# A change to a kernel

A Trainium2 kernel in raw Bass. Each change is traced through the code before it is run; then its result is given, and at the end why.

## The inputs

From the reference program:

~~~python
kernel_name = 'mk_lm_tower_d1_tok_ids1024_r4_2f111e'
~~~

The reference program's inputs, by name, type and shape:

~~~text
x: int32 [64, 256]
L0_tok_tok_emb: float32 [8000, 256]
L0_tok_pos_emb: float32 [512, 256]
L0_tok_wq: float32 [128, 256]
L0_tok_bq: float32 [128]
L0_tok_wk: float32 [128, 256]
L0_tok_bk: float32 [128]
L0_tok_wv: float32 [128, 256]
L0_tok_bv: float32 [128]
L0_tok_wo: float32 [256, 256]
L0_tok_bo: float32 [256]
L0_tok_gamma: float32 [256]
L0_tok_beta: float32 [256]
L0_attn_Wq: float32 [256, 256]
L0_attn_bq: float32 [256]
L0_attn_Wk: float32 [256, 256]
L0_attn_bk: float32 [256]
L0_attn_Wv: float32 [256, 256]
L0_attn_bv: float32 [256]
L0_attn_Wo: float32 [256, 256]
L0_attn_bo: float32 [256]
L0_ffn_router_w: float32 [32, 256]
L0_ffn_router_b: float32 [32]
L0_ffn_weights1: float32 [32, 256, 64]
L0_ffn_bias1: float32 [32, 64]
L0_ffn_weights2: float32 [32, 64, 256]
L0_ffn_bias2: float32 [32, 256]
~~~

## The kernel

This version passes the check below. Parts that the changes do not touch are left out, as marked.

~~~python
from contextlib import ExitStack
import concourse.bass as bass
from concourse import mybir
F32 = mybir.dt.float32
BF16 = mybir.dt.bfloat16
I32 = mybir.dt.int32
ALU = mybir.AluOpType
ACT = mybir.ActivationFunctionType
AX = mybir.AxisListType
P = 128
NS, T = 64, 256
D = 256
DK = 128
NH, DH = 16, 16
E, HID = 32, 64
EPS = 1e-5
TT = T // P
CC = D // P
NTOK = NS * T
NTILE = NTOK // P
MTILES = NTILE + E
PARTS = 6
QPART = (0, 1, 2, 0, 1, 0)
KPART = (0, 0, 0, 1, 1, 2)
MASKED = -1e30
SLOTS = NH
AHEAD = (("ids", 0), ("gather", 3), ("embed", 6), ("embed_turn", 7), ("tok_qkv", 8), ("tok_scores", 9),
         ("tok_softmax", 10), ("tok_turn", 11), ("tok_mix", 12), ("tok_out", 13), ("stats1", 14), ("rstd1", 15),
         ("norm1", 16), ("affine", 17), ("stats2", 18), ("rstd2", 19), ("norm2", 20), ("norm_turn", 20),
         ("project_qk", 21), ("project_v", 22), ("split", 22), ("stack", 23), ("residual", 24))
BEHIND = (("recip", 1), ("take_mix", 2), ("recip_turn", 3), ("scale_mix", 4), ("out2", 6), ("stats3", 7), ("rstd3", 8), ("norm3", 9),
          ("router_turn", 10), ("logits", 11), ("choose", 12), ("rank", 13), ("place", 14))
class Seq:
    def __init__(self, n, par, pair):
        self.n, self.par, self.pair = n, par, pair
def seq_at(pair, k):
    if isinstance(pair, int):
        n = 2 * pair + k
        return Seq(n, n % 2, n // 2) if 0 <= n < NS else None
    return Seq(2 * pair + k, k % 2, pair + k // 2)
def later(s, k=1):
    return not isinstance(s.n, int) or s.n >= k
def iteration(ops, pair, k):
    here, before = seq_at(pair, k), seq_at(pair, k - 1)
    ahead = (seq_at(pair, k + 2), seq_at(pair, k + 1))
    def call(name, *args):
        if name in ops and args[0] is not None:
            ops[name](*args)
# ... lines 49 to 60 left out
def run_iterations(eng, ops):
    for it in range(-2, 3):
        iteration(ops, 0, it)
    last = (NS - 4) // 2
    with eng.Fori(1, last) as pair:
        iteration(ops, pair, 1)
        iteration(ops, pair, 2)
    for it in range(2 * last + 1, NS + 1):
        iteration(ops, 0, it)
def build(nc, a):
    slopes = [float((2.0 ** -0.5) * (2.0 ** -0.5) ** i) for i in range(NH)]
    out = a["out"]
    hidden = nc.dram_tensor("hidden_dram", (NTOK, D), F32)
    LIST = (E + 2) * NTOK
    lists = nc.dram_tensor("lists_dram", (LIST, 1), I32)
    with ExitStack() as ctx:
        def sb(name, shape, dt=F32):
            return ctx.enter_context(nc.sbuf_tensor(name, shape, dt))
        def sem(name):
            return ctx.enter_context(nc.semaphore(name))
# ... lines 81 to 95 left out
        w1 = sb("w1", [P, E, CC * HID + 1])
        w2 = sb("w2", [HID + 1, E, D])
        ident = sb("ident", [P, P])
        minus_half = sb("minus_half", [P, TT])
        rel = sb("rel", [P, 3 * P])
        alibi = sb("alibi", [P, NH, 3 * P])
        tri = sb("tri", [P, P], BF16)
        ones = sb("ones", [P, P], BF16)
# ... lines 104 to 107 left out
        ids = [sb(f"ids{i}", [P, TT], I32) for i in range(2)]
# ... lines 109 to 115 left out
        pT1 = sb("pT1", [P, TT, T])
        headT = sb("headT", [P, T])
        h0 = sb("h0", [P, TT, D])
        bn = [sb(f"bn{i}", [P, TT, 6]) for i in range(3)]
        mv = [sb(f"mv{i}", [P, TT, 2]) for i in range(3)]
        ve = [sb(f"ve{i}", [P, TT]) for i in range(3)]
        rstd = [sb(f"rstd{i}", [P, TT]) for i in range(3)]
        xhat = sb("xhat", [P, TT, D])
        xg = sb("xg", [P, TT, D])
        h1 = sb("h1", [P, TT, D])
        h1b = [sb(f"h1b{i}", [P, TT, D]) for i in range(2)]
        xn = sb("xn", [P, TT, D])
# ... lines 128 to 138 left out
        rsums = sb("rsums", [P, TT, NH])
        rexp = sb("rexp", [P, TT, D])
        yT, ynT = sb("yT", [P, 2, T]), sb("ynT", [P, 2, T])
        h2 = [sb(f"h2{i}", [P, TT, D]) for i in range(2)]
        xf = sb("xf", [P, TT, D])
        xfT = sb("xfT", [P, CC, T])
        lg, eq, onehot_f = (sb(n, [P, TT, E]) for n in ("lg", "eq", "onehot_f"))
# ... lines 146 to 155 left out
        cum = sb("cum", [E, 1])
        ones_col = sb("ones_col", [E, 1])
        table = sb("table", [1, 2, MTILES], I32)
        NB = 4
        eoid = sb("eoid", [P, 2 * NB], I32)
        eid = [eoid[:, i:i + 1] for i in range(NB)]
        oid = [eoid[:, NB + i:NB + i + 1] for i in range(NB)]
        spare, at = alibi[:].rearrange("p h k -> p (h k)"), [0]
        def in_alibi(width, rows=P):
            at[0] += width
            return spare[0:rows, at[0] - width:at[0]]
        he = [in_alibi(D) for _ in range(NB)]
        oe = [in_alibi(D) for _ in range(NB)]
        xe = [in_alibi(D) for _ in range(2)]
        xeT = [in_alibi(D).rearrange("p (c t) -> p c t", c=CC) for _ in range(2)]
        w1e = [in_alibi(CC * HID + 1) for _ in range(2)]
        hT = [in_alibi(P, HID + 1) for _ in range(2)]
        ebn = [in_alibi(6) for _ in range(NB)]
        emv = [in_alibi(2) for _ in range(NB)]
        eve = [in_alibi(1) for _ in range(NB)]
        ers = [in_alibi(1) for _ in range(NB)]
        below = in_alibi(NTILE, E)
        passed = in_alibi(MTILES, E)
        tab_f = in_alibi(4 * MTILES, 1).rearrange("p (n t) -> p n t", n=4)
        wo_a = xhat[:]
        row_bias = xg[:]
        bv_rep = rexp[:].rearrange("p t (a k) -> p (t a) k", a=2)
        sentinel = h2[0][:, 0, :].bitcast(I32)
        def bank(name):
            return ctx.enter_context(nc.psum_tensor(name, [P, 512], F32))
        ps_s = [bank("ps_s0"), bank("ps_s1")]
        ps_t = [bank("ps_t0"), bank("ps_t1")]
        ps_y = bank("ps_y")
        ps_a, ps_b = bank("ps_a"), bank("ps_b")
        ps_c = bank("ps_c")
# ... lines 191 to 194 left out
        dve_const = sem("dve_const")
# ... lines 196 to 202 left out
        ve_ready = [sem(f"ve_ready{i}") for i in range(3)]
        rstd_ready = [sem(f"rstd_ready{i}") for i in range(3)]
# ... lines 205 to 224 left out
        xhat_ready, xn_ready = sem("xhat_ready"), sem("xn_ready")
# ... lines 226 to 228 left out
        rsums_ready, ynT_ready, h2_ready, xf_ready = (sem(n) for n in ("rsums_ready", "ynT_ready", "h2_ready", "xf_ready"))
# ... lines 230 to 234 left out
        he_in = [sem(f"he_in{i}") for i in range(NB)]
        oe_out = [sem(f"oe_out{i}") for i in range(NB)]
        he_clear = sem("he_clear")
        e_bn, e_mv, e_ve, e_rs, e_xe = (sem(n) for n in ("e_bn", "e_mv", "e_ve", "e_rs", "e_xe"))
        e_xeT, e_xeTs, e_w1, e_h, e_hs, e_y, e_o, e_oid = (sem(n) for n in ("e_xeT", "e_xeTs", "e_w1", "e_h", "e_hs", "e_y", "e_o", "e_oid"))
        passed_sp, passed_pool, passed_dve = sem("passed_sp"), sem("passed_pool"), sem("passed_dve")
        def wait_alone(eng, passed_waits, semaphore, value):
            eng.wait_ge(semaphore, value)
            eng.sem_inc(passed_waits, 1)
        row = lambda v: v.rearrange("(a n) -> a n", a=1)
        LOADS = [
# ... lines 246 to 258 left out
        EXPERT_LOADS = [(w1[:, :, c * HID:(c + 1) * HID], a["w1"][:, c * P:(c + 1) * P, :].rearrange("e p m -> p e m"))
# ... lines 260 to 262 left out
        ALL_LOADED = 16 * len(LOADS)
        EXPERTS_LOADED = 16 * len(EXPERT_LOADS)
        POOL_CONST = 19
        DVE_CONST = NH + 6
        block = ctx.enter_context(nc.Block())
        @block.sync
        def _(sp):
            for dst, src in LOADS:
                sp.dma_start(dst, src).then_inc(loaded, 16)
            sp.wait_ge(pool_const, POOL_CONST)
            for dst, src in EXPERT_LOADS:
                sp.dma_start(dst, src, allow_slow_non_contiguous=True).then_inc(experts_loaded, 16)
            for i in range(LIST // (P * 256)):
                sp.dma_start(lists[i * P * 256:(i + 1) * P * 256, :].rearrange("(p n) a -> p (n a)", p=P),
                             sentinel).then_inc(lists_clear, 16)
            def load_ids(s):
                sp.wait_ge(pool_const, POOL_CONST)
                if later(s, 2):
                    sp.wait_ge(rows_in[s.par], 32 * s.pair)
                sp.dma_start(ids[s.par][:], a["ids"][bass.ds(s.n, 1), :, :].rearrange("a p t -> (a p) t")
                             ).then_inc(ids_in[s.par], 16)
            def stack(s):
                sp.wait_ge(pool_const, POOL_CONST)
                wait_alone(sp, passed_sp, part1_ready, 2 * s.n + 2)
                wait_alone(sp, passed_sp, part3_ready, 2 * s.n + 2)
                if later(s, 2):
                    sp.wait_ge(scores_done, NH * (s.n - 1))
                for b in range(PARTS):
                    for dst, src, which in ((qst, part[0], QPART), (kst, part[1], KPART)):
                        sp.dma_start(dst[s.par][DH * b:DH * (b + 1), :, :], src[:, which[b], :, :]
                                     ).then_inc(stacked[s.par], 16)
            def store_h2(s):
                sp.wait_ge(pool_const, POOL_CONST)
                sp.wait_ge(h2_ready, s.n + 1)
                sp.dma_start(hidden[bass.ds(s.n * T, T), :].rearrange("(t p) c -> p t c", p=P), h2[s.par][:]
                             ).then_inc(h2_out[s.par], 16)
            run_iterations(sp, dict(ids=load_ids, stack=stack, stats3=store_h2))
            sp.wait_ge(tab_dve, 4)
            for i in range(2):
                sp.wait_ge(placed[i], 32 * (NS // 2))
                sp.wait_ge(h2_out[i], 16 * (NS // 2))
            def load_tile(i, b):
                at = sp.value_load(table[0:1, 1, bass.ds(i, 1)], min_val=0, max_val=LIST - P)
                sp.dma_start(eid[b], lists[bass.ds(at, P), :]).then_inc(eid_in[b], 16)
            for i in range(5):
                if i >= NB:
                    sp.wait_ge(he_in[i % NB], 16)
                    sp.wait_ge(e_oid, i - NB + 1)
                load_tile(i, i % NB)
            with sp.Fori(0, MTILES // NB - 2) as r:
                for u in range(NB):
                    b = (u + 5) % NB
                    sp.wait_ge(pool_const, POOL_CONST)
                    sp.wait_ge(e_oid, NB * r + u + 2)
                    sp.wait_ge(he_in[b], 16 * (r + (u + 5) // NB))
                    load_tile(NB * r + u + 5, b)
            for i in range(MTILES - 2 * NB + 5, MTILES):
                sp.wait_ge(he_in[i % NB], 16 * (i // NB))
                sp.wait_ge(e_oid, i - NB + 1)
                load_tile(i, i % NB)
        @block.gpsimd
        def _(pool):
            g = nc.gpsimd
# ... lines 326 to 362 left out
            def embed(s):
# ... lines 364 to 366 left out
                if later(s):
                    pool.wait_ge(h0_ready, s.n)
                g.tensor_tensor(xb[:], x[s.par][:], tok_bias[:], ALU.add).then_inc(xb_ready, 1)
            def rstd_of(i):
                def f(s):
                    wait_alone(pool, passed_pool, mv_ready[i], s.n + 1)
                    g.tensor_scalar(ve[i][:], mv[i][:, :, 1], EPS, None, ALU.add).then_inc(ve_ready[i], 1)
                    pool.wait_ge(ve_ready[i], s.n + 1)
                    g.tensor_tensor(rstd[i][:], ve[i][:], minus_half[:], ALU.pow).then_inc(rstd_ready[i], 1)
                return f
            def affine(s):
                pool.wait_ge(xhat_ready, s.n + 1)
                g.tensor_tensor(xg[:], xhat[:], gamma[:], ALU.mult).then_inc(xg_ready, 1)
                pool.wait_ge(xg_ready, s.n + 1)
                if later(s):
                    pool.wait_ge(xn_ready, s.n)
                    pool.wait_ge(h1b_ready, s.n)
                g.tensor_tensor(h1[:], xg[:], beta[:], ALU.add).then_inc(h1_ready, 1)
            def residual(s):
                pool.wait_ge(h1_ready, s.n + 1)
                if later(s, 2):
                    pool.wait_ge(h2_ready, s.n - 1)
                g.tensor_tensor(h1b[s.par][:], h1[:], attn_bias[:], ALU.add).then_inc(h1b_ready, 1)
# ... lines 390 to 403 left out
            def rank(s):
                pool.wait_ge(rank_done, s.n + 1)
                g.tensor_tensor(acc[:], acc[:], onehot[:, 0, :], ALU.add).then_inc(acc_half, 1)
                pool.wait_ge(acc_half, s.n + 1)
                g.tensor_tensor(acc[:], acc[:], onehot[:, 1, :], ALU.add).then_inc(acc_ready, 1)
            def place(s):
# ... lines 410 to 414 left out
                for t in range(TT):
                    g.indirect_dma_start(out=lists[:, :], out_offset=bass.IndirectOffsetOnAxis(ap=place_i[s.par][:, t:t + 1], axis=0),
                                         in_=number[s.par][:, t:t + 1], in_offset=None).then_inc(placed[s.par], 16)
            run_iterations(pool, dict(gather=gather, embed=embed, rstd1=rstd_of(0), rstd2=rstd_of(1), rstd3=rstd_of(2), affine=affine,
                                      residual=residual, split=split, recip=recip, rank=rank, place=place))
            def fetch(i, b, turn, first=False):
                if first:
                    pool.wait_ge(he_clear, NB)
                else:
                    pool.wait_ge(e_o, i - NB + 1)
                wait_alone(pool, passed_pool, eid_in[b], 16 * (turn + 1))
                g.indirect_dma_start(out=he[b], out_offset=None, in_=hidden[:, :],
                                     in_offset=bass.IndirectOffsetOnAxis(ap=eid[b], axis=0),
                                     bounds_check=NTOK - 1, oob_is_err=False).then_inc(he_in[b], 16)
            def e_rstd(i, b):
                wait_alone(pool, passed_pool, e_mv, i + 1)
                g.tensor_scalar(eve[b], emv[b][:, 1:2], EPS, None, ALU.add).then_inc(e_ve, 1)
                pool.wait_ge(e_ve, i + 1)
                g.tensor_tensor(ers[b], eve[b], minus_half[:, 0:1], ALU.pow).then_inc(e_rs, 1)
            def send(i, b):
                wait_alone(pool, passed_pool, e_o, i + 1)
                g.indirect_dma_start(out=out, out_offset=bass.IndirectOffsetOnAxis(ap=oid[b], axis=0),
                                     in_=oe[b], in_offset=None, bounds_check=NTOK - 1, oob_is_err=False).then_inc(oe_out[b], 16)
            for i in range(3):
                fetch(i, i, 0, True)
            e_rstd(0, 0)
            e_rstd(1, 1)
            fetch(3, 3, 0, True)
            e_rstd(2, 2)
            send(0, 0)
            with pool.Fori(0, MTILES // NB - 1) as r:
                for u in range(NB):
                    fetch(NB * r + u + 4, u, r + 1)
                    e_rstd(NB * r + u + 3, (u + 3) % NB)
                    send(NB * r + u + 1, (u + 1) % NB)
            e_rstd(MTILES - 1, NB - 1)
            for i in range(MTILES - 3, MTILES):
                send(i, i % NB)
            for b in range(NB):
                pool.wait_ge(oe_out[b], 16 * (MTILES // NB))
        @block.scalar
        def _(act):
# ... lines 457 to 459 left out
            def embed_turn(s):
                act.wait_ge(xT_done, s.n + 1)
                if later(s):
                    act.wait_ge(v_done, s.n)
                s_.activation(xT[:].rearrange("p c t -> p (c t)"), ps_a[:], ACT.Copy).then_inc(xT_ready, 1)
            def tok_qkv(s):
                act.wait_ge(qk_done, s.n + 1)
                if later(s):
                    act.wait_ge(s1_done, s.n)
                s_.activation(qkT[:, 0, :], ps_b[:, 0:T], ACT.Identity, bias=bq_scaled[:, 0:1], scale=DK ** -0.5).then_inc(q_ready, 1)
# ... lines 470 to 478 left out
            def tok_turn(s):
                act.wait_ge(pT1_done, s.n + 1)
                if later(s):
                    act.wait_ge(head_done, s.n)
                s_.activation(pT1[:].rearrange("p c t -> p (c t)"), ps_a[:], ACT.Copy).then_inc(pT1_ready, 1)
            def norm_turn(s):
                act.wait_ge(xnT_done, s.n + 1)
                if later(s):
                    act.wait_ge(V_done, s.n)
                s_.activation(xnT[:].rearrange("p c t -> p (c t)"), ps_b[:], ACT.Copy).then_inc(xnT_ready, 1)
            def project_qk(s):
                for i, (done, ps) in enumerate(((Q_done, ps_a), (K_done, ps_b))):
                    act.wait_ge(done, s.n + 1)
                    if later(s):
                        act.wait_ge(stacked[1 - s.par], 192 * (s.pair + s.par))
                        act.wait_ge(part3_ready, 2 * s.n)
                    for gr in range(2):
                        last = s_.activation(part[i][:, 0, gr, :], ps[:, gr * T:(gr + 1) * T], ACT.Identity,
                                             bias=bqk2[:, i, gr:gr + 1])
                    last.then_inc(part1_ready, 1)
# ... lines 499 to 522 left out
            def take_mix(s):
                act.wait_ge(mix_done, NH * s.n + NH)
                if later(s):
                    act.wait_ge(ynT_ready, s.n)
                s_.activation(yT[:].rearrange("p g t -> p (g t)"), ps_y[:], ACT.Copy).then_inc(yT_ready, 1)
            def router_turn(s):
                act.wait_ge(xfT_done, s.n + 1)
                if later(s):
                    act.wait_ge(logits_done, s.n)
                s_.activation(xfT[:].rearrange("p c t -> p (c t)"), ps_c[:], ACT.Copy).then_inc(xfT_ready, 1)
# ... lines 533 to 535 left out
            act.wait_ge(tab_dve, 4)
            act.wait_ge(experts_loaded, EXPERTS_LOADED)
            def turned(i, b):
                act.wait_ge(e_xeT, i + 1)
                if not isinstance(i, int) or i >= 2:
                    act.wait_ge(e_h, i - 1)
                s_.activation(xeT[b][:].rearrange("p c t -> p (c t)"), ps_s[b][:, 0:D], ACT.Copy).then_inc(e_xeTs, 1)
                e = act.value_load(table[0:1, 0, bass.ds(i, 1)], min_val=0, max_val=E - 1)
                s_.activation(w1e[b][:, None, :], w1[:, bass.ds(e, 1), :], ACT.Copy).then_inc(e_w1, 1)
            def hidden_relu(i, b):
                act.wait_ge(e_h, i + 1)
                if not isinstance(i, int) or i >= 2:
                    act.wait_ge(e_y, i - 1)
                act.wait_ge(e_w1, i + 1)
                s_.activation(hT[b][0:HID, :], ps_t[b][0:HID, 0:P], ACT.Relu, bias=w1e[b][0:HID, CC * HID:]).then_inc(e_hs, 1)
            def step(i, b):
                turned(i + 1, 1 - b)
                hidden_relu(i, b)
# ... lines 554 to 562 left out
        def _(dve):
            v = nc.vector
            dve.wait_ge(loaded, ALL_LOADED)
            dve.wait_ge(pool_const, POOL_CONST)
            for h in range(NH):
                v.tensor_scalar(alibi[:, h, :], rel[:], slopes[h], 4.0, ALU.mult, ALU.mult).then_inc(dve_const, 1)
            v.tensor_tensor(wo[:], wo_a[:, 0, :], wo_a[:, 1, :], ALU.add).then_inc(dve_const, 1)
            v.tensor_scalar(bq_scaled[:], bqk[:, 0:1], DK ** -0.5, None, ALU.mult).then_inc(dve_const, 1)
            for i, col in enumerate((bv1[:, 0:1], bv2[:, 0:1], bv2[:, 1:2])):
                v.tensor_copy(bv_rep[:, i, :], col.to_broadcast([P, P]))
# ... lines 573 to 594 left out
            def tok_softmax(s):
                dve.wait_ge(s1_done, s.n + 1)
                if later(s):
                    dve.wait_ge(p1_ready, s.n)
                v.tensor_reduce(nmax1[:], ps_b[:].rearrange("p (t k) -> p t k", t=TT), AX.X, ALU.max, negate=True).then_inc(nmax1_ready, 1)
            def tok_turn(s):
                dve.wait_ge(p1_ready, s.n + 1)
                v.reciprocal(rsum1[:], sum1[:]).then_inc(rsum1_ready, 1)
            def tok_mix(s):
                dve.wait_ge(head_done, s.n + 1)
                if later(s):
                    dve.wait_ge(out1_done, s.n)
                v.tensor_copy(headT[:], ps_b[:, 0:T]).then_inc(head_ready, 1)
# ... lines 608 to 614 left out
                last.then_inc(h0_ready, 1)
            def stats(i, src, s):
                for t in range(TT):
                    last = v.bn_stats(bn[i][:, t, :], src[:, t, :])
                last.then_inc(bn_ready[i], 1)
                wait_alone(dve, passed_dve, bn_ready[i], s.n + 1)
                for t in range(TT):
                    last = v.bn_aggr(mv[i][:, t, :], bn[i][:, t, :])
                last.then_inc(mv_ready[i], 1)
            def normalize(i, dst, src):
                for t in range(TT):
                    last = v.tensor_scalar(dst[:, t, :], src[:, t, :], mv[i][:, t, 0:1], rstd[i][:, t:t + 1], ALU.subtract, ALU.mult)
                return last
            def stats1(s):
                dve.wait_ge(h0_ready, s.n + 1)
                if later(s):
                    dve.wait_ge(rstd_ready[0], s.n)
                stats(0, h0, s)
            def norm1(s):
                dve.wait_ge(rstd_ready[0], s.n + 1)
                if later(s):
                    dve.wait_ge(xg_ready, s.n)
                normalize(0, xhat, h0).then_inc(xhat_ready, 1)
            def stats2(s):
                dve.wait_ge(h1_ready, s.n + 1)
                stats(1, h1, s)
            def norm2(s):
                dve.wait_ge(rstd_ready[1], s.n + 1)
                if later(s):
                    dve.wait_ge(xnT_done, s.n)
                normalize(1, xn, h1).then_inc(xn_ready, 1)
            def project_qk(s):
                for i, ps in enumerate((ps_a, ps_b)):
                    dve.wait_ge(part1_ready, 2 * s.n + i + 1)
                    if later(s):
                        dve.wait_ge(part3_ready, 2 * s.n)
                    for gr in range(2):
                        last = v.scalar_tensor_tensor(out=rest[i][:, gr, :], in0=ps[:, gr * T:(gr + 1) * T],
                                                      scalar=bqk2[:, i, gr:gr + 1], in1=part[i][:, 0, gr, :],
                                                      op0=ALU.add, op1=ALU.subtract)
                    last.then_inc(rest_ready, 1)
# ... lines 656 to 672 left out
            def recip(s):
                dve.wait_ge(pr_ready, NH * s.n + NH)
                if later(s):
                    dve.wait_ge(rexp_ready, s.n)
                v.reciprocal(rsums[:], sums[s.par][:]).then_inc(rsums_ready, 1)
# ... lines 678 to 683 left out
            def stats3(s):
                dve.wait_ge(out2_done, s.n + 1)
                dve.wait_ge(h1b_ready, s.n + 1)
                if later(s, 2):
                    dve.wait_ge(h2_out[s.par], 16 * s.pair)
                v.tensor_tensor(h2[s.par][:].rearrange("p t c -> p (t c)"), ps_c[:], h1b[s.par][:].rearrange("p t c -> p (t c)"),
                                ALU.add).then_inc(h2_ready, 1)
                dve.wait_ge(h2_ready, s.n + 1)
                stats(2, h2[s.par], s)
            def norm3(s):
                dve.wait_ge(rstd_ready[2], s.n + 1)
                if later(s):
                    dve.wait_ge(xfT_done, s.n)
                normalize(2, xf, h2[s.par]).then_inc(xf_ready, 1)
            def choose(s):
                dve.wait_ge(logits_done, s.n + 1)
                wide = [P, TT, E]
                v.tensor_tensor(lg[:].rearrange("p t e -> p (t e)"), ps_c[:, 0:TT * E], router_b[:].rearrange("p t e -> p (t e)"),
                                ALU.add).then_inc(route, 1)
                dve.wait_ge(route, 5 * s.n + 1)
                v.tensor_reduce(top[:], lg[:], AX.X, ALU.max).then_inc(route, 1)
                dve.wait_ge(route, 5 * s.n + 2)
                v.tensor_tensor(eq[:], lg[:], top[:, :, None].to_broadcast(wide), ALU.is_equal).then_inc(route, 1)
                dve.wait_ge(route, 5 * s.n + 3)
                v.tensor_tensor(onehot_f[:], eq[:], rev[:], ALU.mult).then_inc(route, 1)
                dve.wait_ge(route, 5 * s.n + 4)
                v.tensor_reduce(best[:], onehot_f[:], AX.X, ALU.max).then_inc(route, 1)
                dve.wait_ge(route, 5 * s.n + 5)
                if later(s):
                    dve.wait_ge(acc_ready, s.n)
                v.tensor_tensor(onehot[:], rev[:], best[:, :, None].to_broadcast(wide), ALU.is_equal).then_inc(onehot_ready, 1)
# ... lines 715 to 748 left out
            dve.wait_ge(route, 5 * NS + 3)
            v.tensor_tensor(tab_f[:, 3, :], tab_f[:, 0, :], tab_f[:, 2, :], ALU.subtract).then_inc(route, 1)
            dve.wait_ge(route, 5 * NS + 4)
            v.tensor_copy(table[:, 0, :], tab_f[:, 1, :])
            v.tensor_scalar(table[:, 1, :], tab_f[:, 3, :], float(P), None, ALU.mult).then_inc(tab_dve, 1)
            def e_norm(i, b, turn):
                dve.wait_ge(he_in[b], 16 * (turn + 1))
                if not isinstance(i, int) or i >= NB:
                    dve.wait_ge(oe_out[b], 16 * turn)
                v.tensor_copy(oid[b], eid[b]).then_inc(e_oid, 1)
                v.bn_stats(ebn[b], he[b]).then_inc(e_bn, 1)
                wait_alone(dve, passed_dve, e_bn, i + 1)
                v.bn_aggr(emv[b], ebn[b]).then_inc(e_mv, 1)
            def e_scale(i, b, b2):
                dve.wait_ge(e_rs, i + 1)
                if not isinstance(i, int) or i >= 2:
                    dve.wait_ge(e_xeT, i - 1)
                v.tensor_scalar(xe[b2], he[b], emv[b][:, 0:1], ers[b][:, 0:1], ALU.subtract, ALU.mult).then_inc(e_xe, 1)
            def e_out(i, b, b2):
                dve.wait_ge(e_y, i + 1)
                v.scalar_tensor_tensor(out=oe[b], in0=(ps_a, ps_b)[b2][:, 0:D], scalar=0.0, in1=he[b],
                                       op0=ALU.max, op1=ALU.add).then_inc(e_o, 1)
            e_norm(0, 0, 0)
            e_norm(1, 1, 0)
            e_scale(0, 0, 0)
            e_scale(1, 1, 1)
            e_norm(2, 2, 0)
            e_out(0, 0, 0)
            with dve.Fori(0, MTILES // NB - 1) as r:
                for u in range(NB):
                    e_norm(NB * r + u + 3, (u + 3) % NB, r + (u + 3) // NB)
                    e_scale(NB * r + u + 2, (u + 2) % NB, u % 2)
                    e_out(NB * r + u + 1, (u + 1) % NB, (u + 1) % 2)
            e_norm(MTILES - 1, NB - 1, MTILES // NB - 1)
            e_scale(MTILES - 2, NB - 2, 0)
            e_out(MTILES - 3, 1, 1)
            e_scale(MTILES - 1, NB - 1, 1)
            e_out(MTILES - 2, 2, 0)
            e_out(MTILES - 1, 3, 1)
        @block.tensor
        def _(pe):
            m = nc.tensor
# ... lines 791 to 796 left out
            def turn_tokens(dst, src):
                for c in range(CC):
                    for t in range(TT):
                        last = m.transpose(dst[:, c * T + t * P:c * T + (t + 1) * P], src[:, t, c * P:(c + 1) * P], ident[:])
                return last
            def by_channel(dst, w, xt):
                for c in range(CC):
                    last = m.matmul(dst, w[c], xt[:, c, :], start=(c == 0), stop=(c == CC - 1))
                return last
# ... lines 806 to 811 left out
            def embed_turn(s):
                pe.wait_ge(x_ready, s.n + 1)
                if later(s):
                    pe.wait_ge(vpad_ready, s.n)
                turn_tokens(ps_a, x[s.par]).then_inc(xT_done, 1)
# ... lines 817 to 829 left out
            def tok_turn(s):
                pe.wait_ge(p1_ready, s.n + 1)
                pe.wait_ge(v_ready, s.n + 1)
                turn_tokens(ps_a, p1).then_inc(pT1_done, 1)
            def tok_mix(s):
                pe.wait_ge(pT1_ready, s.n + 1)
                by_channel(ps_b[:, 0:T], [v1[:, t, :] for t in range(TT)], pT1).then_inc(head_done, 1)
            def tok_out(s):
                pe.wait_ge(head_ready, s.n + 1)
                for t in range(TT):
                    last = m.matmul(ps_a[:, t * D:(t + 1) * D], headT[:, t * P:(t + 1) * P], wo[:], start=True, stop=True)
                last.then_inc(out1_done, 1)
            def norm_turn(s):
                pe.wait_ge(xn_ready, s.n + 1)
                turn_tokens(ps_b, xn).then_inc(xnT_done, 1)
            def project_qk(s):
                pe.wait_ge(xnT_ready, s.n + 1)
                pe.wait_ge(h0_ready, s.n + 1)
                for gr in range(2):
                    last = by_channel(ps_a[:, gr * T:(gr + 1) * T], [wq2[:, c, gr * P:(gr + 1) * P] for c in range(CC)], xnT)
                last.then_inc(Q_done, 1)
                for gr in range(2):
                    last = by_channel(ps_b[:, gr * T:(gr + 1) * T], [wk2[:, c, gr * P:(gr + 1) * P] for c in range(CC)], xnT)
                last.then_inc(K_done, 1)
            def project_v(s):
                pe.wait_ge(rest_ready, 2 * s.n + 1)
                by_token(ps_a, xnT, wv2, D).then_inc(V_done, 1)
# ... lines 857 to 884 left out
            def recip_turn(s):
                pe.wait_ge(rexp_ready, s.n + 1)
                if later(s):
                    pe.wait_ge(place_step, 2 * s.n)
                turn_tokens(ps_c, rexp).then_inc(rT_done, 1)
            def out2(s):
                pe.wait_ge(ynT_ready, s.n + 1)
                by_token(ps_c, ynT, wo2, D).then_inc(out2_done, 1)
            def router_turn(s):
                pe.wait_ge(xf_ready, s.n + 1)
                turn_tokens(ps_c, xf).then_inc(xfT_done, 1)
            def logits(s):
                pe.wait_ge(xfT_ready, s.n + 1)
                by_token(ps_c, xfT, router, E).then_inc(logits_done, 1)
# ... lines 899 to 924 left out
            def e_turn(i, b):
                pe.wait_ge(e_xe, i + 1)
                if not isinstance(i, int) or i >= 2:
                    pe.wait_ge(e_xeTs, i - 1)
                for c in range(CC):
                    last = m.transpose(ps_s[b][:, c * P:(c + 1) * P], xe[b][:, c * P:(c + 1) * P], ident[:])
                last.then_inc(e_xeT, 1)
            def e_hidden(i, b):
                pe.wait_ge(e_xeTs, i + 1)
                pe.wait_ge(e_w1, i + 1)
                if not isinstance(i, int) or i >= 2:
                    pe.wait_ge(e_hs, i - 1)
                for c in range(CC):
                    last = m.matmul(ps_t[b][0:HID, 0:P], w1e[b][:, c * HID:(c + 1) * HID], xeT[b][:, c, :], start=(c == 0), stop=(c == CC - 1))
                last.then_inc(e_h, 1)
            def e_output(i, b):
                e = pe.value_load(table[0:1, 0, bass.ds(i, 1)], min_val=0, max_val=E - 1)
                pe.wait_ge(e_hs, i + 1)
                if not isinstance(i, int) or i >= 2:
                    pe.wait_ge(e_o, i - 1)
                m.matmul((ps_a, ps_b)[b][:, 0:D], hT[b][:], w2[:, bass.ds(e, 1), :], start=True, stop=True).then_inc(e_y, 1)
            def step(i, b):
                e_turn(i + 1, 1 - b)
                e_output(i, b)
                e_hidden(i + 1, 1 - b)
            e_turn(0, 0)
            e_hidden(0, 0)
            step(0, 0)
            step(1, 1)
            with pe.Fori(1, MTILES // 2 - 1) as r:
                step(2 * r, 0)
                step(2 * r + 1, 1)
            step(MTILES - 2, 0)
            e_output(MTILES - 1, 1)
def kernel(**inputs):
    import numpy as np
    import concourse.bacc as bacc
    from concourse.bass_utils import run_bass_kernel_spmd
    i = {k: np.asarray(v) for k, v in inputs.items()}
    tok, attn, ffn = (lambda n: i["L0_tok_" + n]), (lambda n: i["L0_attn_" + n]), (lambda n: i["L0_ffn_" + n])
    half = NH // 2
    def head_cols(w):
        return w.reshape(-1, half, 2, DH).transpose(0, 2, 3, 1).reshape(-1, D)
    arrays = {
        "ids": i["x"].reshape(NS, TT, P).transpose(0, 2, 1),
        "tok_emb": tok("tok_emb"), "pos_emb": tok("pos_emb"),
        "wqT": tok("wq").T, "wkT": tok("wk").T, "wvT": tok("wv").T, "woT": tok("wo").T,
        "bq": tok("bq")[:, None], "bk": tok("bk")[:, None], "bv": tok("bv")[:, None], "bo": tok("bo"),
        "gamma": tok("gamma"), "beta": tok("beta"),
        "wq2T": head_cols(attn("Wq").T), "wk2T": head_cols(attn("Wk").T), "wv2T": attn("Wv").T, "wo2T": attn("Wo").T,
        "bq2": head_cols(attn("bq")).reshape(2, P).T, "bk2": head_cols(attn("bk")).reshape(2, P).T,
        "bv2": attn("bv").reshape(2, P).T, "bo2": attn("bo"),
        "routerT": ffn("router_w").T, "router_b": ffn("router_b"),
        "w1": ffn("weights1"), "b1T": ffn("bias1").T, "w2": ffn("weights2"), "b2": ffn("bias2"),
    }
    arrays = {k: np.ascontiguousarray(v) for k, v in arrays.items()}
    nc = bacc.Bacc("TRN2", target_bir_lowering=False, num_devices=1)
    args = {k: nc.dram_tensor(f"in_{k}_dram", v.shape, mybir.dt.from_np(v.dtype), kind="ExternalInput").ap()
            for k, v in arrays.items()}
    args["out"] = nc.dram_tensor("out_dram", (NTOK, D), F32, kind="ExternalOutput").ap()
    build(nc, args)
    r = run_bass_kernel_spmd(nc, [{f"in_{k}_dram": v for k, v in arrays.items()}], core_ids=[0])
    return r.results[0]["out_dram"].reshape(NS, T, D)
~~~

## The check

Each version is built for the chip and then run in the instruction-level simulator with its race detector on. The run must end, and the outputs must be finite and agree with the reference within bounds. A version can fail by a data race, a semaphore race, a deadlock, NaN or inf, wrong values, a read of memory that it has not written, or a refusal by the build. The simulator fills memory that was never written with NaN and refuses most reads of bytes that still belong to an earlier tile.

## Change 1, to the kernel above

~~~diff
--- before.py
+++ after.py
@@ -23,6 +23,7 @@
 QPART = (0, 1, 2, 0, 1, 0)
 KPART = (0, 0, 0, 1, 1, 2)
 MASKED = -1e30
+ROW = D + 2
 SLOTS = NH
 AHEAD = (("ids", 0), ("gather", 3), ("embed", 6), ("embed_turn", 7), ("tok_qkv", 8), ("tok_scores", 9),
          ("tok_softmax", 10), ("tok_turn", 11), ("tok_mix", 12), ("tok_out", 13), ("stats1", 14), ("rstd1", 15),
@@ -70,7 +71,7 @@
 def build(nc, a):
     slopes = [float((2.0 ** -0.5) * (2.0 ** -0.5) ** i) for i in range(NH)]
     out = a["out"]
-    hidden = nc.dram_tensor("hidden_dram", (NTOK, D), F32)
+    hidden = nc.dram_tensor("hidden_dram", (NTOK, ROW), F32)
     LIST = (E + 2) * NTOK
     lists = nc.dram_tensor("lists_dram", (LIST, 1), I32)
     with ExitStack() as ctx:
@@ -97,7 +98,6 @@
         w2 = sb("w2", [HID + 1, E, D])
         ident = sb("ident", [P, P])
         minus_half = sb("minus_half", [P, TT])
-        rel = sb("rel", [P, 3 * P])
         alibi = sb("alibi", [P, NH, 3 * P])
         tri = sb("tri", [P, P], BF16)
         ones = sb("ones", [P, P], BF16)
@@ -117,9 +117,9 @@
         headT = sb("headT", [P, T])
         h0 = sb("h0", [P, TT, D])
         bn = [sb(f"bn{i}", [P, TT, 6]) for i in range(3)]
-        mv = [sb(f"mv{i}", [P, TT, 2]) for i in range(3)]
+        mv = [sb(f"mv{i}", [P, TT, 2]) for i in range(2)]
         ve = [sb(f"ve{i}", [P, TT]) for i in range(3)]
-        rstd = [sb(f"rstd{i}", [P, TT]) for i in range(3)]
+        rstd = [sb(f"rstd{i}", [P, TT]) for i in range(2)]
         xhat = sb("xhat", [P, TT, D])
         xg = sb("xg", [P, TT, D])
         h1 = sb("h1", [P, TT, D])
@@ -139,7 +139,7 @@
         rsums = sb("rsums", [P, TT, NH])
         rexp = sb("rexp", [P, TT, D])
         yT, ynT = sb("yT", [P, 2, T]), sb("ynT", [P, 2, T])
-        h2 = [sb(f"h2{i}", [P, TT, D]) for i in range(2)]
+        h2 = [sb(f"h2{i}", [P, TT, ROW]) for i in range(2)]
         xf = sb("xf", [P, TT, D])
         xfT = sb("xfT", [P, CC, T])
         lg, eq, onehot_f = (sb(n, [P, TT, E]) for n in ("lg", "eq", "onehot_f"))
@@ -156,7 +156,7 @@
         cum = sb("cum", [E, 1])
         ones_col = sb("ones_col", [E, 1])
         table = sb("table", [1, 2, MTILES], I32)
-        NB = 4
+        NB = 8
         eoid = sb("eoid", [P, 2 * NB], I32)
         eid = [eoid[:, i:i + 1] for i in range(NB)]
         oid = [eoid[:, NB + i:NB + i + 1] for i in range(NB)]
@@ -164,23 +164,20 @@
         def in_alibi(width, rows=P):
             at[0] += width
             return spare[0:rows, at[0] - width:at[0]]
-        he = [in_alibi(D) for _ in range(NB)]
-        oe = [in_alibi(D) for _ in range(NB)]
+        he = [in_alibi(ROW) for _ in range(NB)]
         xe = [in_alibi(D) for _ in range(2)]
         xeT = [in_alibi(D).rearrange("p (c t) -> p c t", c=CC) for _ in range(2)]
         w1e = [in_alibi(CC * HID + 1) for _ in range(2)]
         hT = [in_alibi(P, HID + 1) for _ in range(2)]
-        ebn = [in_alibi(6) for _ in range(NB)]
-        emv = [in_alibi(2) for _ in range(NB)]
-        eve = [in_alibi(1) for _ in range(NB)]
-        ers = [in_alibi(1) for _ in range(NB)]
         below = in_alibi(NTILE, E)
         passed = in_alibi(MTILES, E)
         tab_f = in_alibi(4 * MTILES, 1).rearrange("p (n t) -> p n t", n=4)
+        oe = [t[:, i, :] for t in (h0, h1b[0], h1b[1], xn) for i in range(TT)]
         wo_a = xhat[:]
         row_bias = xg[:]
         bv_rep = rexp[:].rearrange("p t (a k) -> p (t a) k", a=2)
-        sentinel = h2[0][:, 0, :].bitcast(I32)
+        sentinel = h2[0][:, 0, 0:D].bitcast(I32)
+        rel = pT1[:].rearrange("p t k -> p (t k)")[:, 0:3 * P]
         def bank(name):
             return ctx.enter_context(nc.psum_tensor(name, [P, 512], F32))
         ps_s = [bank("ps_s0"), bank("ps_s1")]
@@ -235,8 +232,12 @@
         he_in = [sem(f"he_in{i}") for i in range(NB)]
         oe_out = [sem(f"oe_out{i}") for i in range(NB)]
         he_clear = sem("he_clear")
-        e_bn, e_mv, e_ve, e_rs, e_xe = (sem(n) for n in ("e_bn", "e_mv", "e_ve", "e_rs", "e_xe"))
+        e_xe = sem("e_xe")
         e_xeT, e_xeTs, e_w1, e_h, e_hs, e_y, e_o, e_oid = (sem(n) for n in ("e_xeT", "e_xeTs", "e_w1", "e_h", "e_hs", "e_y", "e_o", "e_oid"))
+        def moments(i, s):
+            if i == 2:
+                return h2[s.par][:, :, D:ROW], h2[s.par][:, :, D + 1]
+            return mv[i][:], rstd[i][:]
         passed_sp, passed_pool, passed_dve = sem("passed_sp"), sem("passed_pool"), sem("passed_dve")
         def wait_alone(eng, passed_waits, semaphore, value):
             eng.wait_ge(semaphore, value)
@@ -293,10 +294,10 @@
                                      ).then_inc(stacked[s.par], 16)
             def store_h2(s):
                 sp.wait_ge(pool_const, POOL_CONST)
-                sp.wait_ge(h2_ready, s.n + 1)
+                sp.wait_ge(rstd_ready[2], s.n + 1)
                 sp.dma_start(hidden[bass.ds(s.n * T, T), :].rearrange("(t p) c -> p t c", p=P), h2[s.par][:]
                              ).then_inc(h2_out[s.par], 16)
-            run_iterations(sp, dict(ids=load_ids, stack=stack, stats3=store_h2))
+            run_iterations(sp, dict(ids=load_ids, stack=stack, norm3=store_h2))
             sp.wait_ge(tab_dve, 4)
             for i in range(2):
                 sp.wait_ge(placed[i], 32 * (NS // 2))
@@ -304,22 +305,14 @@
             def load_tile(i, b):
                 at = sp.value_load(table[0:1, 1, bass.ds(i, 1)], min_val=0, max_val=LIST - P)
                 sp.dma_start(eid[b], lists[bass.ds(at, P), :]).then_inc(eid_in[b], 16)
-            for i in range(5):
-                if i >= NB:
-                    sp.wait_ge(he_in[i % NB], 16)
-                    sp.wait_ge(e_oid, i - NB + 1)
-                load_tile(i, i % NB)
-            with sp.Fori(0, MTILES // NB - 2) as r:
-                for u in range(NB):
-                    b = (u + 5) % NB
+            for b in range(NB):
+                load_tile(b, b)
+            with sp.Fori(0, MTILES // NB - 1) as r:
+                for b in range(NB):
                     sp.wait_ge(pool_const, POOL_CONST)
-                    sp.wait_ge(e_oid, NB * r + u + 2)
-                    sp.wait_ge(he_in[b], 16 * (r + (u + 5) // NB))
-                    load_tile(NB * r + u + 5, b)
-            for i in range(MTILES - 2 * NB + 5, MTILES):
-                sp.wait_ge(he_in[i % NB], 16 * (i // NB))
-                sp.wait_ge(e_oid, i - NB + 1)
-                load_tile(i, i % NB)
+                    sp.wait_ge(e_oid, NB * r + b + 1)
+                    sp.wait_ge(he_in[b], 16 * (r + 1))
+                    load_tile(NB * r + b + NB, b)
         @block.gpsimd
         def _(pool):
             g = nc.gpsimd
@@ -370,9 +363,9 @@
             def rstd_of(i):
                 def f(s):
                     wait_alone(pool, passed_pool, mv_ready[i], s.n + 1)
-                    g.tensor_scalar(ve[i][:], mv[i][:, :, 1], EPS, None, ALU.add).then_inc(ve_ready[i], 1)
+                    g.tensor_scalar(ve[i][:], moments(i, s)[0][:, :, 1], EPS, None, ALU.add).then_inc(ve_ready[i], 1)
                     pool.wait_ge(ve_ready[i], s.n + 1)
-                    g.tensor_tensor(rstd[i][:], ve[i][:], minus_half[:], ALU.pow).then_inc(rstd_ready[i], 1)
+                    g.tensor_tensor(moments(i, s)[1], ve[i][:], minus_half[:], ALU.pow).then_inc(rstd_ready[i], 1)
                 return f
             def affine(s):
                 pool.wait_ge(xhat_ready, s.n + 1)
@@ -417,8 +410,8 @@
                                          in_=number[s.par][:, t:t + 1], in_offset=None).then_inc(placed[s.par], 16)
             run_iterations(pool, dict(gather=gather, embed=embed, rstd1=rstd_of(0), rstd2=rstd_of(1), rstd3=rstd_of(2), affine=affine,
                                       residual=residual, split=split, recip=recip, rank=rank, place=place))
-            def fetch(i, b, turn, first=False):
-                if first:
+            def fetch(i, b, turn):
+                if isinstance(i, int) and i < NB:
                     pool.wait_ge(he_clear, NB)
                 else:
                     pool.wait_ge(e_o, i - NB + 1)
@@ -426,29 +419,24 @@
                 g.indirect_dma_start(out=he[b], out_offset=None, in_=hidden[:, :],
                                      in_offset=bass.IndirectOffsetOnAxis(ap=eid[b], axis=0),
                                      bounds_check=NTOK - 1, oob_is_err=False).then_inc(he_in[b], 16)
-            def e_rstd(i, b):
-                wait_alone(pool, passed_pool, e_mv, i + 1)
-                g.tensor_scalar(eve[b], emv[b][:, 1:2], EPS, None, ALU.add).then_inc(e_ve, 1)
-                pool.wait_ge(e_ve, i + 1)
-                g.tensor_tensor(ers[b], eve[b], minus_half[:, 0:1], ALU.pow).then_inc(e_rs, 1)
             def send(i, b):
                 wait_alone(pool, passed_pool, e_o, i + 1)
                 g.indirect_dma_start(out=out, out_offset=bass.IndirectOffsetOnAxis(ap=oid[b], axis=0),
                                      in_=oe[b], in_offset=None, bounds_check=NTOK - 1, oob_is_err=False).then_inc(oe_out[b], 16)
-            for i in range(3):
-                fetch(i, i, 0, True)
-            e_rstd(0, 0)
-            e_rstd(1, 1)
-            fetch(3, 3, 0, True)
-            e_rstd(2, 2)
-            send(0, 0)
-            with pool.Fori(0, MTILES // NB - 1) as r:
+            FETCH = 5
+            def step(r, u):
+                fetch(NB * r + u + FETCH, (u + FETCH) % NB, r + (u + FETCH) // NB)
+                send(NB * r + u, u)
+            for i in range(FETCH):
+                fetch(i, i, 0)
+            for u in range(NB):
+                step(0, u)
+            with pool.Fori(1, MTILES // NB - 1) as r:
                 for u in range(NB):
-                    fetch(NB * r + u + 4, u, r + 1)
-                    e_rstd(NB * r + u + 3, (u + 3) % NB)
-                    send(NB * r + u + 1, (u + 1) % NB)
-            e_rstd(MTILES - 1, NB - 1)
-            for i in range(MTILES - 3, MTILES):
+                    step(r, u)
+            for u in range(NB - FETCH):
+                step(MTILES // NB - 1, u)
+            for i in range(MTILES - FETCH, MTILES):
                 send(i, i % NB)
             for b in range(NB):
                 pool.wait_ge(oe_out[b], 16 * (MTILES // NB))
@@ -536,12 +524,12 @@
             act.wait_ge(tab_dve, 4)
             act.wait_ge(experts_loaded, EXPERTS_LOADED)
             def turned(i, b):
-                act.wait_ge(e_xeT, i + 1)
+                e = act.value_load(table[0:1, 0, bass.ds(i, 1)], min_val=0, max_val=E - 1)
                 if not isinstance(i, int) or i >= 2:
                     act.wait_ge(e_h, i - 1)
+                s_.activation(w1e[b][:, None, :], w1[:, bass.ds(e, 1), :], ACT.Copy).then_inc(e_w1, 1)
+                act.wait_ge(e_xeT, i + 1)
                 s_.activation(xeT[b][:].rearrange("p c t -> p (c t)"), ps_s[b][:, 0:D], ACT.Copy).then_inc(e_xeTs, 1)
-                e = act.value_load(table[0:1, 0, bass.ds(i, 1)], min_val=0, max_val=E - 1)
-                s_.activation(w1e[b][:, None, :], w1[:, bass.ds(e, 1), :], ACT.Copy).then_inc(e_w1, 1)
             def hidden_relu(i, b):
                 act.wait_ge(e_h, i + 1)
                 if not isinstance(i, int) or i >= 2:
@@ -565,7 +553,7 @@
             dve.wait_ge(loaded, ALL_LOADED)
             dve.wait_ge(pool_const, POOL_CONST)
             for h in range(NH):
-                v.tensor_scalar(alibi[:, h, :], rel[:], slopes[h], 4.0, ALU.mult, ALU.mult).then_inc(dve_const, 1)
+                v.tensor_scalar(alibi[:, h, :], rel, slopes[h], 4.0, ALU.mult, ALU.mult).then_inc(dve_const, 1)
             v.tensor_tensor(wo[:], wo_a[:, 0, :], wo_a[:, 1, :], ALU.add).then_inc(dve_const, 1)
             v.tensor_scalar(bq_scaled[:], bqk[:, 0:1], DK ** -0.5, None, ALU.mult).then_inc(dve_const, 1)
             for i, col in enumerate((bv1[:, 0:1], bv2[:, 0:1], bv2[:, 1:2])):
@@ -615,15 +603,16 @@
                 last.then_inc(h0_ready, 1)
             def stats(i, src, s):
                 for t in range(TT):
-                    last = v.bn_stats(bn[i][:, t, :], src[:, t, :])
+                    last = v.bn_stats(bn[i][:, t, :], src[:, t, 0:D])
                 last.then_inc(bn_ready[i], 1)
                 wait_alone(dve, passed_dve, bn_ready[i], s.n + 1)
                 for t in range(TT):
-                    last = v.bn_aggr(mv[i][:, t, :], bn[i][:, t, :])
+                    last = v.bn_aggr(moments(i, s)[0][:, t, :], bn[i][:, t, :])
                 last.then_inc(mv_ready[i], 1)
-            def normalize(i, dst, src):
-                for t in range(TT):
-                    last = v.tensor_scalar(dst[:, t, :], src[:, t, :], mv[i][:, t, 0:1], rstd[i][:, t:t + 1], ALU.subtract, ALU.mult)
+            def normalize(i, dst, src, s):
+                mean, scale = moments(i, s)
+                for t in range(TT):
+                    last = v.tensor_scalar(dst[:, t, :], src[:, t, 0:D], mean[:, t, 0:1], scale[:, t:t + 1], ALU.subtract, ALU.mult)
                 return last
             def stats1(s):
                 dve.wait_ge(h0_ready, s.n + 1)
@@ -634,7 +623,7 @@
                 dve.wait_ge(rstd_ready[0], s.n + 1)
                 if later(s):
                     dve.wait_ge(xg_ready, s.n)
-                normalize(0, xhat, h0).then_inc(xhat_ready, 1)
+                normalize(0, xhat, h0, s).then_inc(xhat_ready, 1)
             def stats2(s):
                 dve.wait_ge(h1_ready, s.n + 1)
                 stats(1, h1, s)
@@ -642,7 +631,7 @@
                 dve.wait_ge(rstd_ready[1], s.n + 1)
                 if later(s):
                     dve.wait_ge(xnT_done, s.n)
-                normalize(1, xn, h1).then_inc(xn_ready, 1)
+                normalize(1, xn, h1, s).then_inc(xn_ready, 1)
             def project_qk(s):
                 for i, ps in enumerate((ps_a, ps_b)):
                     dve.wait_ge(part1_ready, 2 * s.n + i + 1)
@@ -686,7 +675,7 @@
                 dve.wait_ge(h1b_ready, s.n + 1)
                 if later(s, 2):
                     dve.wait_ge(h2_out[s.par], 16 * s.pair)
-                v.tensor_tensor(h2[s.par][:].rearrange("p t c -> p (t c)"), ps_c[:], h1b[s.par][:].rearrange("p t c -> p (t c)"),
+                v.tensor_tensor(h2[s.par][:, :, 0:D], ps_c[:].rearrange("p (t c) -> p t c", t=TT), h1b[s.par][:],
                                 ALU.add).then_inc(h2_ready, 1)
                 dve.wait_ge(h2_ready, s.n + 1)
                 stats(2, h2[s.par], s)
@@ -694,7 +683,7 @@
                 dve.wait_ge(rstd_ready[2], s.n + 1)
                 if later(s):
                     dve.wait_ge(xfT_done, s.n)
-                normalize(2, xf, h2[s.par]).then_inc(xf_ready, 1)
+                normalize(2, xf, h2[s.par], s).then_inc(xf_ready, 1)
             def choose(s):
                 dve.wait_ge(logits_done, s.n + 1)
                 wide = [P, TT, E]
@@ -751,40 +740,33 @@
             dve.wait_ge(route, 5 * NS + 4)
             v.tensor_copy(table[:, 0, :], tab_f[:, 1, :])
             v.tensor_scalar(table[:, 1, :], tab_f[:, 3, :], float(P), None, ALU.mult).then_inc(tab_dve, 1)
-            def e_norm(i, b, turn):
+            def e_take(i, b, turn):
                 dve.wait_ge(he_in[b], 16 * (turn + 1))
-                if not isinstance(i, int) or i >= NB:
+                if not isinstance(turn, int) or turn:
                     dve.wait_ge(oe_out[b], 16 * turn)
                 v.tensor_copy(oid[b], eid[b]).then_inc(e_oid, 1)
-                v.bn_stats(ebn[b], he[b]).then_inc(e_bn, 1)
-                wait_alone(dve, passed_dve, e_bn, i + 1)
-                v.bn_aggr(emv[b], ebn[b]).then_inc(e_mv, 1)
-            def e_scale(i, b, b2):
-                dve.wait_ge(e_rs, i + 1)
                 if not isinstance(i, int) or i >= 2:
                     dve.wait_ge(e_xeT, i - 1)
-                v.tensor_scalar(xe[b2], he[b], emv[b][:, 0:1], ers[b][:, 0:1], ALU.subtract, ALU.mult).then_inc(e_xe, 1)
-            def e_out(i, b, b2):
+                v.tensor_scalar(xe[b % 2], he[b][:, 0:D], he[b][:, D:D + 1], he[b][:, D + 1:ROW], ALU.subtract, ALU.mult).then_inc(e_xe, 1)
+            def e_out(i, b):
                 dve.wait_ge(e_y, i + 1)
-                v.scalar_tensor_tensor(out=oe[b], in0=(ps_a, ps_b)[b2][:, 0:D], scalar=0.0, in1=he[b],
+                v.scalar_tensor_tensor(out=oe[b], in0=(ps_a, ps_b)[b % 2][:, 0:D], scalar=0.0, in1=he[b][:, 0:D],
                                        op0=ALU.max, op1=ALU.add).then_inc(e_o, 1)
-            e_norm(0, 0, 0)
-            e_norm(1, 1, 0)
-            e_scale(0, 0, 0)
-            e_scale(1, 1, 1)
-            e_norm(2, 2, 0)
-            e_out(0, 0, 0)
-            with dve.Fori(0, MTILES // NB - 1) as r:
+            TAKE = 3
+            def step(r, u):
+                e_take(NB * r + u + TAKE, (u + TAKE) % NB, r + (u + TAKE) // NB)
+                e_out(NB * r + u, u)
+            for i in range(TAKE):
+                e_take(i, i, 0)
+            for u in range(NB):
+                step(0, u)
+            with dve.Fori(1, MTILES // NB - 1) as r:
                 for u in range(NB):
-                    e_norm(NB * r + u + 3, (u + 3) % NB, r + (u + 3) // NB)
-                    e_scale(NB * r + u + 2, (u + 2) % NB, u % 2)
-                    e_out(NB * r + u + 1, (u + 1) % NB, (u + 1) % 2)
-            e_norm(MTILES - 1, NB - 1, MTILES // NB - 1)
-            e_scale(MTILES - 2, NB - 2, 0)
-            e_out(MTILES - 3, 1, 1)
-            e_scale(MTILES - 1, NB - 1, 1)
-            e_out(MTILES - 2, 2, 0)
-            e_out(MTILES - 1, 3, 1)
+                    step(r, u)
+            for u in range(NB - TAKE):
+                step(MTILES // NB - 1, u)
+            for i in range(MTILES - TAKE, MTILES):
+                e_out(i, i % NB)
         @block.tensor
         def _(pe):
             m = nc.tensor
@@ -937,25 +919,29 @@
                 for c in range(CC):
                     last = m.matmul(ps_t[b][0:HID, 0:P], w1e[b][:, c * HID:(c + 1) * HID], xeT[b][:, c, :], start=(c == 0), stop=(c == CC - 1))
                 last.then_inc(e_h, 1)
-            def e_output(i, b):
-                e = pe.value_load(table[0:1, 0, bass.ds(i, 1)], min_val=0, max_val=E - 1)
+            def e_output(i, b, e):
                 pe.wait_ge(e_hs, i + 1)
                 if not isinstance(i, int) or i >= 2:
                     pe.wait_ge(e_o, i - 1)
                 m.matmul((ps_a, ps_b)[b][:, 0:D], hT[b][:], w2[:, bass.ds(e, 1), :], start=True, stop=True).then_inc(e_y, 1)
+            def expert_of(i):
+                return pe.value_load(table[0:1, 0, bass.ds(i, 1)], min_val=0, max_val=E - 1)
             def step(i, b):
+                e = expert_of(i - 1)
                 e_turn(i + 1, 1 - b)
-                e_output(i, b)
-                e_hidden(i + 1, 1 - b)
+                e_hidden(i, b)
+                e_output(i - 1, 1 - b, e)
             e_turn(0, 0)
+            e_turn(1, 1)
             e_hidden(0, 0)
-            step(0, 0)
             step(1, 1)
-            with pe.Fori(1, MTILES // 2 - 1) as r:
-                step(2 * r, 0)
+            step(2, 0)
+            with pe.Fori(1, (MTILES - 2) // 2) as r:
                 step(2 * r + 1, 1)
-            step(MTILES - 2, 0)
-            e_output(MTILES - 1, 1)
+                step(2 * r + 2, 0)
+            e_hidden(MTILES - 1, 1)
+            for i in range(MTILES - 2, MTILES):
+                e_output(i, i % 2, expert_of(i))
 def kernel(**inputs):
     import numpy as np
     import concourse.bacc as bacc
~~~

### Trace

1. The hunks, in order.
 - `ROW = D + 2` = 258. `hidden` becomes (16384, 258).
 - `rel` loses its own buffer and becomes a view of `pT1`. `mv` and `rstd` shrink to two entries. `h2` gets rows of 258.
 - `NB` goes from 4 to 8, affecting `eoid`, `he`, `he_in`, `oe_out`. `oe` moves into `h0`, `h1b`, `xn`. `ebn`, `emv`, `eve`, `ers` and their semaphores go. `sentinel` is sliced to 0:D.
 - `moments` sends LayerNorm 3 statistics into columns 256 and 257 of `h2`.
 - SP: `store_h2` moves to the `norm3` slot and waits on `rstd_ready[2]`; the tile loads are re-rolled.
 - Pool: `e_rstd` goes; fetch and send are re-pipelined with `FETCH = 5`.
 - ACT: in `turned`, the `w1e` copy precedes the `e_xeT` wait.
 - DVE: `e_take` replaces `e_norm` and `e_scale`; `TAKE = 3`.
 - PE: transposes lead, and `e_output` trails by one tile.

2. Space. `in_alibi` now hands out he 8*258 = 2064, xe 512, xeT 512, w1e 2*129 = 258, hT 256, below 128, passed 160, tab_f 640: 4530 columns of 16*384 = 6144. SBUF outside falls: 1536 bytes leave with `rel`, while `h2` gains 32 and `eoid` 32. Nothing overflows.

3. Is `rel` intact when DVE reads it? Its writer is in left-out Pool lines using that name; the view is 384 of 512 fp32 columns, and the kernel already applies `[:]` to such views (`hT[b][:]`). DVE waits for `pool_const`, then reads `rel` 16 times. The first printed write to `pT1` is ACT's `tok_turn`, behind `pT1_done`, behind PE's `p1_ready`. The DVE `nmax1` that softmax needs is issued after the alibi loop, so the reads precede it. Closed.

4. LayerNorm 3. `bn_aggr` writes mean and variance to columns 256:258 and raises `mv_ready[2]`. Pool waits, reads column 257 into `ve[2]`, waits `ve_ready[2]`, then writes the power into column 257. The variance is overwritten only after it was consumed. DVE's `norm3` waits `rstd_ready[2]`. Shapes agree: `[:, :, D:ROW][:, :, 1]` and `[:, :, D + 1]` are [128, 2]; `scale[:, t:t+1]` is [128, 1]. The sum writes `h2[...][:, :, 0:D]` from `ps_c` viewed [128, 2, 256], with a single PSUM input.

5. Could the store read an incomplete row, or the next sequence overwrite it? The store waits `rstd_ready[2] >= s.n + 1`, which follows the sum, `bn_aggr` and the power. Sequence s+2 writes the same parity only after `h2_out[s.par] >= 16 * s.pair`: for n=2, 16; for n=62, 496. Pool's access at s is ordered by DVE's earlier `norm3`. The first store therefore carries 258 written columns. SP's slot is later than `rstd3` in the `BEHIND` list, so its producer is placed earlier; `iteration` is partly left out, and no printed producer of rstd3(s) needs the store of s.

6. SP trips. Tiles 0..7 load first. At r=0,b=0, tile 8 waits `e_oid >= 1` and `he_in[0] >= 16`: both readers of `eid[0]` are done. Last r=18,b=7 loads tile 159 after `e_oid >= 152` and `he_in[7] >= 304`. Every tile is loaded once.

7. Pool trips. Fetches 0..4; step(0,0) fetches 5 and sends 0; step(0,3) fetches 8 into slot 0 after `e_o >= 1` and `eid_in[0] >= 32`. Loop r=1..18 ends with fetch 156 and send 151; three more steps fetch 157..159 and send 152..154; then 155..159 go. Each slot gets 20 sends, 320 = 16*20. The `he_clear` writer is left out; the printed wait asks for NB.

8. DVE trips. Takes 0..2; step(0,5) takes tile 8, slot 0, turn 1, waiting `he_in[0] >= 32` and `oe_out[0] >= 16`. The loop ends with take 154, out 151; five steps take 155..159 and out 152..156; outs 157..159 finish. `oid[b]` and the later `oe[b]` write both follow the previous send of that slot. `xe[b % 2]` is rewritten after `e_xeT >= i - 1`. The two pointer scalars are both fp32 and so have the same dtype, as the Trainium skill's Vector page demands of a pair.

9. Are `oe`'s new homes free? `h0` is read by DVE, `h1b` by DVE `stats3` after Pool's `h1b_ready`, `xn` by PE's `norm_turn`. The first `e_out` waits `e_y >= 1`, raised by PE after its whole main phase. TT=2 over four buffers gives eight distinct slots.

10. ACT. Can the early `w1e` copy hit live alibi data? It follows `tab_dve >= 4`, raised by DVE after the last routing work, which depends on all logits and thus all scores. For later tiles, `e_h >= i - 1` frees the PE reader, and `hidden_relu(i - 2)`, which reads the bias column, is earlier on ACT's strict FIFO by the printed `step`. `xeT[b]` has the same guard. The ACT driver tail is left out, unchanged.

11. PE. Turns 0, 1, hidden 0, then step(1): turn 2, hidden 1, output 0. Loop r=1..78 covers steps 3..158; afterwards hidden 159 and outputs 158, 159. Parities: step(2r+1,1) writes `ps_s[0]`, `ps_t[1]`, `ps_a`. Guards: `ps_s[b]` by `e_xeTs >= i - 1`, `ps_t[b]` by `e_hs >= i - 1`, `ps_a/ps_b` by `e_o >= i - 1`. Each names the reader two tiles back, so no bank is shared with a reader.

12. Does the ring lock? DVE take 3 needs `e_xeT >= 2`: turns 0 and 1 need only takes 0 and 1. Out 0 needs output 0, which needs relu 0 (ACT after turned 0, 1), turn 2 (take 2) and hidden 1. In general PE step i needs take i+1, made in DVE step i-2 after out(i-3), whose output came in PE step i-2. ACT relu(i-1) sits after turned(i), fed by turn(i) in step i-1, and needs `e_y >= i - 2`, already given. Pool's fetch u+5 needs out(u-3), and eid for it needs take(u-3). Take u+3 needs send(u-5), behind only fetch(u). No cycle.

13. Weighing: no fault emerged. The riskiest new access is the power written over the variance in `h2` while SP stores the row; `sp.wait_ge(rstd_ready[2], s.n + 1)` closes it. Residual risk lies in left-out lines that size themselves by `NB`. The forecast is a pass.

Verdict before the run: it passes the check (chance of passing: 87 in 100).

### Result

The version failed with a data race.

~~~text
RaceCondition: Single-core race (core 0)
WRITE(alibi) without proper synchronization with prior op READ(alibi) which is Activation instruction #3461, but this WRITE is only synchronized with Activation instructions through #3458.
Prior Instruction I-2711 : ACT Activation wait:S[e_w1]>=1 out=[dt.float32@alibi_set+3346:[[6144, 64], [1, 128]]] in=[dt.float32@ps_t0_set:[[512, 64], [1, 128]], dt.float32@alibi_set+3216:[[6144, 64], [1, 1]], 1, 0] func=ActivationFunctionType.Relu  update:S[e_hs]++1
Current Instruction I-2728 : ACT Activation out=[dt.float32@alibi_set+3088:[[6144, 128], [1, 129]]] in=[dt.float32@w1_set:R[Activation_tmp_2726][[4128, 128], [1, 129]], 0, 1, 0] func=ActivationFunctionType.Copy  update:S[e_w1]++1
~~~

## Trying a fix

Both instructions are on ACT. Column 3088 starts `w1e[0]` (2064 + 512 + 512), and column 3216 is its bias. I-2711 is `hidden_relu(0)`, reading 3216 and writing `hT[0]` at 3346; I-2728 is the copy of `turned(2)`, rewriting 3088 to 3216. Its guard `e_h >= 1` proves only that PE's hidden matmul 0 finished, which relu 0 itself awaits. Previously `e_xeT >= 3` came first, and PE issued turn 2 after output 0, hence after `e_hs >= 1`. The change hoisted the copy above that wait, and issue order on ACT does not replace completion. A repair must show relu `i - 2` complete: `e_hs >= i - 1`. Waiting in `turned` keeps the early copy. The `xeT` and `hT` rewrites are guarded through PE.

~~~diff
--- before.py
+++ after.py
@@ -528,4 +528,5 @@
                 if not isinstance(i, int) or i >= 2:
                     act.wait_ge(e_h, i - 1)
+                    act.wait_ge(e_hs, i - 1)
                 s_.activation(w1e[b][:, None, :], w1[:, bass.ds(e, 1), :], ACT.Copy).then_inc(e_w1, 1)
                 act.wait_ge(e_xeT, i + 1)
~~~

The wait orders every `w1e[b]` rewrite after the bias read two tiles earlier. It cannot lock: the printed `step` issues relu `i - 2` before `turned(i)`, and that relu needs nothing from `turned(i)`. Later `e_hs` increments come after the wait, and no buffer or count changes. The remaining risk is a second race hidden behind this one in the new Pool, DVE and PE pipelines or in left-out lines that use `NB`; the printed guards look complete. Chance of passing: 85 in 100.

The patched version passed the check.

The run confirms that `e_hs >= i - 1` closes the reported race and that no second fault showed; the patched version was not run on a chip. The patch cures the fault. It gives up only the copy's freedom to start before relu `i - 2` completes, and leaves the copy above the `e_xeT` wait. The kept `e_h` wait is now redundant, since that relu itself waited `e_h >= i - 1`. The lines that call ACT's `step` are left out, so that they go up one tile at a time is inferred; the message shows the order for relu 0 and the copy of `turned(2)`. No other printed place needs mending.

## Why change 1 failed

The deciding rule shows in the message: issue order on ScalarE does not order one activation's write after an earlier activation's read; a wait that proves that read complete, or an explicit drain, has to. Before the change, `e_output(i - 2)` ahead of `e_turn(i)` on PE supplied it. The new PE order removes that cover even behind the old wait. The Trainium skill's PSUM page calls ScalarE's queue strict FIFO, so harm on a chip is unclear, and it was not run.

The trace in hindsight. Step 10 went wrong. It raised the right question, then closed it with "`hidden_relu(i - 2)`, which reads the bias column, is earlier on ACT's strict FIFO". It took issue order on ACT as proof that the earlier read is complete. The Trainium skill's Vector page reports stale same-engine reads, including a ScalarE accumulator output used as the next op's scale. Those are read-after-write cases, but they warn against treating queue order as completion.

The code showed the discipline: `pool.wait_ge(xg_ready, s.n + 1)` stands between two Pool operations. Asking which wait implies `e_hs >= i - 1` before the copy would have found none.

Step 11 checked the new PE order for trips and bank reuse only. It did not ask what the old order of `e_output(i - 2)` before `e_turn(i)` had guaranteed to ACT. Step 13 carried the error of step 10 into "no fault emerged".

To carry over. When a write is hoisted above a wait, or another engine's order behind that wait changes, list every reader of the buffer, same-engine readers and bias operands included. For each, name the semaphore that proves its completion rather than relying on queue order.
